# A change to a kernel

A Trainium2 kernel in raw Bass. Each change is traced through the code before it is run; then its result is given, and at the end why.

## The inputs

From the reference program:

~~~python
kernel_name = 'mk_lm_tower_d1_tok_ids1024_r4_2e9097'
~~~

The reference program's inputs, by name, type and shape:

~~~text
x: int32 [8, 512]
L0_tok_freqs: float32 [18]
L0_tok_W: float32 [256, 36]
L0_tok_b: float32 [256]
L0_tok_pad_embed: float32 [256]
L0_attn_w_qkv: float32 [768, 256]
L0_attn_w_out: float32 [256, 256]
L0_ffn_W_fc: float32 [1024, 256]
L0_ffn_ln_w: float32 [1024]
L0_ffn_ln_b: float32 [1024]
L0_ffn_W_proj: float32 [256, 1024]
~~~

## The kernel

This version passes the check below. Parts that the changes do not touch are left out, as marked.

~~~python
import concourse.bass as bass
from concourse import mybir
from contextlib import ExitStack
F32 = mybir.dt.float32
BF16 = mybir.dt.bfloat16
F16 = mybir.dt.float16
I32 = mybir.dt.int32
ALU = mybir.AluOpType
ACT = mybir.ActivationFunctionType
AX = mybir.AxisListType
P = 128
NSEQ, TILES = 8, 4
SEQ = TILES * P
D, HID = 256, 1024
HEADS, HD = 16, 16
GROUPS, GH = 4, 4
KD = D // P
HC = HID // P
NFREQ = 18
# ... lines 20 to 25 stand in the diff
LOOP = (2, 5)
LN_EPS = 1e-5
EPS = 1e-6
TWO_PI = 6.283185307179586
MAGIC = 1.5 * 2.0 ** 23
NEG = -1.0e30
PI_A = round(TWO_PI * 2 ** 9) / 2 ** 9
PI_B = round((TWO_PI - PI_A) * 2 ** 27) / 2 ** 27
PI_C = TWO_PI - PI_A - PI_B
MAX_CHUNKS = [(0, 0, 4), (1, 0, 2), (1, 2, 2)] + [(2, h, 1) for h in range(GH)] + [(3, h, 1) for h in range(GH)]
SCORE_CHUNKS = [(0, h, 1) for h in range(GH)] + [(1, h, 1) for h in range(GH)] + [(2, 0, 2), (2, 2, 2), (3, 0, 4)]
LAST_CHUNK = [3, 7, 9, 10]
# ... lines 38 to 43 stand in the diff
              + [(3, n) for n in ("zT2", "zT3", "zT4", "attn", "zT5", "zT6", "zT7")])
def within(s, lo, hi):
    return lo <= s <= hi if isinstance(s, int) else lo < hi
def early(s):
    return isinstance(s, int) and s < 0
# ... lines 49 to 59 left out
    at = s if isinstance(s, int) else LOOP[0]
# ... lines 61 to 66 left out
def score_fill(s, g):
    if isinstance(s, int):
        return TICKS * min(max(4 * s + g, 0), NT) + 2 * TILES * min(max(s - 1 + (g > 2), 0), NSEQ)
    return (TICKS * 4 + 2 * TILES) * s + (TICKS * g + 2 * TILES * (-1 + (g > 2)))
# ... lines 71 to 77 stand in the diff
        def pb(name):
            return ctx.enter_context(nc.psum_tensor(name, [P, 512], F32))
        def sem(name):
            return ctx.enter_context(nc.semaphore(name))
        feat_scr = nc.dram_tensor("feat_scr", [NSEQ, TILES, FEAT, P], F32, kind="Internal").ap()
        part_scr = nc.dram_tensor("part_scr", [NSEQ, 3, 4, P, SEQ], BF16, kind="Internal").ap()
        v_scr = nc.dram_tensor("v_scr", [NSEQ, P, TILES, HEADS, 2 * HD], F32, kind="Internal").ap()
        resid = sb("resid", [P, NSEQ, TILES, D], F32)
        v_stage = sb("v_stage", [P, TILES, HEADS, 2 * HD], F32)
        q_pack = sb("q_pack", [ROWS + MROWS, GROUPS, GH * SEQ], BF16)
        k_pack = sb("k_pack", [ROWS + MROWS, GROUPS, GH * SEQ], BF16)
        v_cur = sb("v_cur", [P, GROUPS, TILES, GH, 2 * HD], F32)
        probs = sb("probs", [P, P_LEN], F32)
        parts = [sb(f"parts{i}", [P, 4, SEQ], BF16) for i in range(3)]
        gelu = sb("gelu", [P, TILES, HID], F32)
        y_hi = sb("y_hi", [P, HC, SEQ], F16)
        y_lo = sb("y_lo", [P, HC, SEQ], F16)
        y_sb = sb("y_sb", [P, 2, SEQ], F32)
        w_qkv = sb("w_qkv", [P, KD, 3 * D], F32)
# ... lines 97 to 99 left out
        w_tok = sb("w_tok", [P, D], F32)
        feat_cur = sb("feat_cur", [P, 4, P], F32)
        cos_t = sb("cos_t", [P, TILES, 2, 64], F32)
        sin_t = sb("sin_t", [P, TILES, 2, 64], F32)
        ident = sb("ident", [P, P], F32)
        ident_b = sb("ident_b", [P, P], BF16)
        tri = sb("tri", [P, P], BF16)
# ... lines 107 to 110 left out
        roped = sb("roped", [P, 512], F32)
        rest = sb("rest", [P, 512], F32)
# ... lines 113 to 120 left out
        xn2 = sb("xn2", [P, TILES, D], F32)
# ... lines 122 to 129 left out
        half_pi = sb("half_pi", [P, 1], F32)
        ones = sb("ones", [P, P], F32)
        lnw_c, lnb_c, lnw_s = sb("lnw_c", [P, HC], F32), sb("lnb_c", [P, HC], F32), sb("lnw_s", [P, HC], F32)
        w_max, w_rmax = sb("w_max", [P, 1], F32), sb("w_rmax", [P, 1], F32)
        abs_sum, tau, ntau = sb("abs_sum", [P, 2], F32), sb("tau", [P, 2], F32), sb("ntau", [P, 2], F32)
        xi, xf, x2pi = sb("xi", [P, NT], I32), sb("xf", [P, NT], F32), sb("x2pi", [P, NT], F32)
        freq_sb = sb("freq_sb", [P, NFREQ], F32)
        feat = probs[:, 0:NT * FEAT].rearrange("p (j f) -> p j f", f=FEAT)
        trig = [probs[:, 1280 + 640 * i:1280 + 640 * i + NT * NFREQ].rearrange("p (j f) -> p j f", f=NFREQ) for i in range(6)]
# ... lines 139 to 146 stand in the diff
        pv_bank = pb("pv_bank")
# ... lines 148 to 157 stand in the diff
        embedded, resid_kept, ln1_hop = sem("embedded"), sem("resid_kept"), sem("ln1_hop")
        ln1_var, ln1_rstd, ln1_done = sem("ln1_var"), sem("ln1_rstd"), sem("ln1_done")
# ... lines 160 to 166 stand in the diff
        max_split, maxT_ps, maxT_sb = sem("max_split"), sem("maxT_ps"), sem("maxT_sb")
        rows_in = [sem(f"rows_in{g}") for g in range(4)]
        score_full, score_read, diag_done = sem("score_full"), sem("score_read"), sem("diag_done")
        pv_done, o_kept, den_hop, attn_done = sem("pv_done"), sem("o_kept"), sem("den_hop"), sem("attn_done")
        bank_full, bank_read = sem("bank_full"), sem("bank_read")
# ... lines 172 to 176 left out
        def wait(eng, s, n):
            if not isinstance(n, int) or n > 0:
                eng.wait_ge(s, n)
        def apart(eng, passed):
            eng.sem_inc(passed, 1)
        def walk(eng, step):
# ... lines 183 to 187 left out
                    step(s, g)
# ... lines 189 to 194 stand in the diff
            return (s, g + lead) if g + lead < 4 else (s + 1, g + lead - 4)
        block = ctx.enter_context(nc.Block())
        @block.sync
        def _(sp):
            sp.dma_start(xi[:, :], x).then_inc(x_in, 16)
            sp.dma_start(freq_sb[:, :], freqs).then_inc(x_in, 16)
            sp.dma_start(ident[:, :], ident_d).then_inc(w3_in, 16)
            sp.wait_ge(prologue_set, 1)
            sp.dma_start(w_tok[0:2 * NFREQ, :], tokw).then_inc(w3_in, 16)
            sp.dma_start(w_tok[2 * NFREQ:2 * NFREQ + 1, :], tokb).then_inc(w3_in, 16)
# ... lines 205 to 229 stand in the diff
                    half = slice((r % 2) * 64, (r % 2) * 64 + 64)
                    for side, pack in ((0, q_pack), (2, k_pack)):
                        src = part_scr[q, :, side + r // 2, half, :].rearrange("i (d h) t -> i d (h t)", h=GH)
# ... lines 233 to 237 left out
                        for a, b, view in views:
                            sp.dma_start(pack[a:b, r, :], view).then_inc(packs_in[r], 16)
                mq, mr = ahead(s, g, 1)
                if within(mq, 0, NSEQ - 1):
# ... lines 242 to 256 stand in the diff
        @block.gpsimd
# ... lines 258 to 263 stand in the diff
                pool.tensor_tensor(dst, src, m_half[:, 0:dst.shape[1]], ALU.pow).then_inc(rstd, 1)
            def low_part(s, c):
                if within(s, 1, NSEQ):
                    pool.wait_ge(y_hi_done, HC * (s - 1) + c + 1)
                    pool.tensor_tensor(y_lo[:, c, :], y_sb[:, 1, :], y_hi[:, c, :], ALU.subtract).then_inc(y_lo_odd, 1)
# ... lines 269 to 275 left out
            def step(s, g):
                T = 4 * s + g
# ... lines 278 to 280 left out
                if within(s if g else s - 1, 0, NSEQ - 1):
                    ps_, pg = (s, g - 1) if g else (s - 1, 3)
# ... lines 283 to 287 left out
                if early(s) and nxt:
# ... lines 289 to 294 stand in the diff
                    pool.wait_ge(rope_terms, n)
                    wait(pool, qkT_ps, n - 1)
                    pool.tensor_tensor(roped[:, :], rope_a[:, :], rope_b[:, :], ALU.add).then_inc(rope_done, 1)
# ... lines 298 to 305 left out
                if g == 1 and within(s, 1, NSEQ):
                    pool.wait_ge(ln2_done, 4 * s)
                    if isinstance(s, int) and s == 1:
# ... lines 309 to 318 stand in the diff
                    low_part(s, 7)
            pow_half(rs1[:, :], ve1[:, :], ln1_var, ln1_rstd, 1)
# ... lines 321 to 341 stand in the diff
                fill = score_fill_at(s, g) + i
                act.wait_ge(score_full, fill + 1)
                if i in (0, 4, 8, 10):
                    wait(act, pv_done, 4 * (T - 1) + kt + 1)
                a = P_OFF[kt] + h * n
                act.activation(probs[:, a:a + nh * n], score_bank[(g + i) % 2][:, 0:nh * n], ACT.Exp).then_inc(score_read, 1)
            def keep_residual(s, g, n):
                act.wait_ge(embedded, n)
                act.activation(resid[:, s + 2, g, :], embed_bank(s, g)[:, 0:D], ACT.Copy).then_inc(resid_kept, 1)
            def step(s, g):
                T = 4 * s + g
                n = T + 9
# ... lines 354 to 359 stand in the diff
                        act.wait_ge(score_full, fill + 1)
                        act.activation(gelu[:, b // 2, (b % 2) * 512:(b % 2) * 512 + 512],
                                       score_bank[b % 2][:, :], ACT.Gelu).then_inc(score_read, 1)
                for t in range(TICKS):
# ... lines 364 to 381 left out
                    if g == 1 and t in (8, 10) and outp:
                        i = (t - 8) // 2
                        act.wait_ge(bank_full, bank_use(s, g, f"xT{i}") + 1)
                        act.activation(x_hi[:, 2 * i:2 * i + 2, :, :].rearrange("p a c n -> p (a c n)"), out_bank[:, :], ACT.Copy).then_inc(x_hi_done, 1)
# ... lines 386 to 401 stand in the diff
        def _(dve):
            def hop(sm, n, instruction):
                instruction.then_inc(sm, 1)
                dve.wait_ge(sm, n)
# ... lines 406 to 420 left out
            def norm1(s, g, n):
                dve.wait_ge(ln1_rstd, n)
                wait(dve, xnT_ps, n - 1)
                dve.tensor_scalar(xn[:, :], resid[:, s + 2, g, :], mv1[:, 0:1], rs1[:, :], ALU.subtract, ALU.mult).then_inc(ln1_done, 1)
            def step(s, g):
                T = 4 * s + g
# ... lines 427 to 432 stand in the diff
                    dve.wait_ge(max_read, TICKS * (T + 2))
                    wait(dve, maxT_ps, T + 1)
# ... lines 435 to 457 left out
                    hop(bank_read, bank_use(0, 2, "bias") + 1, dve.tensor_copy(bias_row[:, :], out_bank[:, 0:D]))
                for t in range(TICKS):
# ... lines 460 to 468 left out
                    if g % 2 == 0 and t == 4 and within(s, 2, NSEQ + 1):
# ... lines 470 to 474 left out
                        dve.scalar_tensor_tensor(out_sb[:, i, :, :], out_bank[:, :].rearrange("p (t d) -> p t d", t=2), w_max[:, :],
# ... lines 476 to 487 stand in the diff
                        o = out_bank[:, :].rearrange("p (t h e) -> p t h e", t=TILES, h=GH)
                        hop(den_hop, T, dve.reciprocal(r_den[:, :, :], o[:, :, :, HD]))
                        dve.tensor_tensor(attn[:, :, pg * 64:pg * 64 + 64].rearrange("p t (h e) -> p t h e", h=GH), o[:, :, :, 0:HD],
                                          r_den[:, :, :].unsqueeze(3).broadcast_to([P, TILES, GH, HD]), ALU.mult).then_inc(bank_read, 1)
# ... lines 492 to 507 left out
                    if g == 1 and t == 5 and outp:
                        dve.wait_ge(ln2_rstd, s)
                        for u in range(TILES):
                            dve.tensor_scalar(xn2[:, u, :], resid[:, s - 1, u, :], mv2[:, u, 0:1], rs2[:, u:u + 1], ALU.subtract, ALU.mult).then_inc(ln2_done, 1)
                    if t == 5 and tile:
# ... lines 513 to 519 stand in the diff
                        dve.tensor_tensor(a4, x4, cos_t[:, g, :, :].unsqueeze(2).broadcast_to([P, 2, 4, 64]), ALU.mult)
                        dve.tensor_tensor(b4[:, :, :, 0:32], x4[:, :, :, 32:64], sin_t[:, g, :, 0:32].unsqueeze(2).broadcast_to([P, 2, 4, 32]), ALU.mult)
                        dve.tensor_tensor(b4[:, :, :, 32:64], x4[:, :, :, 0:32], sin_t[:, g, :, 32:64].unsqueeze(2).broadcast_to([P, 2, 4, 32]), ALU.mult).then_inc(rope_terms, 1)
# ... lines 523 to 526 left out
                    if (g, t - 1) in ZT_CHUNK and outp:
                        c = ZT_CHUNK[g, t - 1]
                        dve.wait_ge(bank_read, bank_use(s, g, f"zT{c}") + 1)
                        dve.tensor_copy(y_hi[:, c, :], y_sb[:, c % 2, :]).then_inc(y_hi_done, 1)
# ... lines 531 to 595 stand in the diff
        @block.tensor
# ... lines 597 to 607 stand in the diff
                return use
            def maximum_chunk(s, g, i, T):
                block_, h, nh = MAX_CHUNKS[i]
                q, r = ahead(s, g, 2)
                n = P * (block_ + 1)
# ... lines 613 to 619 stand in the diff
                    o = (h + j) * SEQ
                    pe.matmul(dst[:, j * n:(j + 1) * n], q_pack[0:ROWS, r, o + block_ * P:o + (block_ + 1) * P],
                              k_pack[0:ROWS, r, o:o + n], start=True, stop=False)
                    last = pe.matmul(dst[:, (j + 1) * n - P:(j + 1) * n], ident_b[:, :], tri[:, :], start=False, stop=True)
                last.then_inc(max_full, 1)
            def score_chunk(s, g, i, T):
                kt, h, nh = SCORE_CHUNKS[i]
# ... lines 627 to 632 stand in the diff
                    o = (h + j) * SEQ + kt * P
                    last = pe.matmul(dst[:, j * n:(j + 1) * n], k_pack[:, g, o:o + P], q_pack[:, g, o:o + n], start=True, stop=True)
                last.then_inc(score_full, 1)
# ... lines 636 to 658 left out
            def down_piece(s, g, t):
# ... lines 660 to 662 left out
                for c in range(t % 2 * HC // 2, (t % 2 + 1) * HC // 2):
                    if g == 0 and t < 2:
                        pe.wait_ge(y_lo_odd if c % 2 else y_lo_even, HC // 2 * (s - 2) + c // 2 + 1)
                    for k, y_part in enumerate((y_hi, y_lo)):
                        last = pe.matmul(out_bank[:, t // 2 * D:(t // 2 + 1) * D], y_part[:, c, u * P:(u + 1) * P], w_down[:, c, :],
                                         start=(c + k == 0), stop=(c + k == HC))
# ... lines 669 to 680 stand in the diff
                tile, score, outp = within(s, -2, NSEQ - 3), within(s, 0, NSEQ - 1), within(s, 1, NSEQ)
                nxt = within(ahead(s, g, 1)[0], -2, NSEQ - 3)
# ... lines 683 to 685 left out
                ps_, pg = (s, g - 1) if g else (s - 1, 3)
# ... lines 687 to 694 left out
                for t in range(TICKS):
# ... lines 696 to 720 left out
                    if t == 5 and before:
                        pe.wait_ge(o_kept, T)
                        bank(s, g, "attn")
# ... lines 724 to 735 stand in the diff
                        if c == 1:
                            last.then_inc(qk_ps, 1)
                    if t == 5 and tile:
                        wait(pe, rest_done, n - 1)
                        for c in range(KD):
                            last = pe.matmul(tile_bank[:, 0:D], xn_t[:, c * P:(c + 1) * P], w_qkv[:, c, 2 * D:3 * D], start=(c == 0), stop=(c == KD - 1))
# ... lines 742 to 760 left out
                    if g == 1 and t in (7, 9) and outp:
# ... lines 762 to 765 left out
                        for j in range(2):
                            for c in range(KD):
                                last = pe.transpose(out_bank[:, (2 * j + c) * P:(2 * j + c + 1) * P], xn2[:, 2 * i + j, c * P:(c + 1) * P], ident[:, :])
                        last.then_inc(bank_full, 1)
                    if (g, t) in ZT_CHUNK and outp:
# ... lines 771 to 773 left out
                        bank(s, g, f"zT{c}")
# ... lines 775 to 786 stand in the diff
                    pe.wait_ge(consts_set, 2)
# ... lines 788 to 801 stand in the diff
    import numpy as np
# ... lines 803 to 807 left out
    w_qkv = f(L0_attn_w_qkv)
    qk = [w_qkv[i * D:(i + 1) * D].reshape(GROUPS, GH, HD, D).transpose(0, 2, 1, 3).reshape(D, D) for i in range(2)]
    wqkv = np.concatenate(qk + [w_qkv[2 * D:]], axis=0).T
# ... lines 811 to 815 left out
        one = np.repeat(np.concatenate([a, b], axis=1), GH, axis=1)
        both = np.stack([one / np.float32(HD ** 0.5), one], axis=1)
        return lay(both.reshape(TILES, P, 2, 64).transpose(1, 0, 2, 3))
    arrays = dict(
        x=lay(f(x).reshape(NT, P).T), freqs=lay(np.broadcast_to(f(L0_tok_freqs), (P, NFREQ))),
        tokw=lay(f(L0_tok_W).T), tokb=lay(f(L0_tok_b).reshape(1, D)), tokpad=lay(f(L0_tok_pad_embed).reshape(1, D)),
# ... lines 822 to 828 stand in the diff
    layer_program(nc, *args, out)
    r = run_bass_kernel_spmd(nc, [{f"in_{k}": arrays[k] for k in INPUTS}], core_ids=[0])
    return r.results[0]["out"].reshape(NSEQ, SEQ, D)
~~~

## The check

Each version is built for the chip and then run in the instruction-level simulator with its race detector on. The run must end, and the outputs must be finite and agree with the reference within bounds. A version can fail by a data race, a semaphore race, a deadlock, NaN or inf, wrong values, a read of memory that it has not written, or a refusal by the build. The simulator fills memory that was never written with NaN and refuses most reads of bytes that still belong to an earlier tile.

## Change 1, to the kernel above

~~~diff
--- before.py
+++ after.py
@@ -20,6 +20,7 @@
 FEAT = 2 * NFREQ + 2
 NT = NSEQ * TILES
 TICKS = 11
+FIRST = 12
 SLOTS = 6
 ROWS = SLOTS * HD
 MROWS = 3
@@ -38,6 +39,9 @@
 P_OFF = [0, 4 * SEQ, 4 * SEQ + 4 * 384, 4 * SEQ + 4 * 384 + 4 * 256]
 P_LEN = 4 * (512 + 384 + 256 + 128)
 ZT_CHUNK = {(2, 7): 0, (2, 9): 1, (3, 0): 2, (3, 2): 3, (3, 3): 4, (3, 7): 5, (3, 8): 6, (3, 9): 7}
+FEAT_PARTS = [slice(0, FIRST), slice(FIRST, NT)]
+ANGLE_PIECES = 6
+LATE_FEATURES = {(-1, 2): (3, 4), (-1, 3): (5, 6, 7)}
 BANK_ORDER = ([(0, n) for n in ("down0", "attn", "attnT0", "attnT1", "proj0")]
               + [(1, n) for n in ("proj1", "attn", "gamma", "xT0", "xT1")]
               + [(2, n) for n in ("down1", "attn", "bias", "zT0", "zT1")]
@@ -71,7 +75,7 @@
 def score_fill_at(s, g):
     return score_fill(s, g) + (2 * TILES if g == 2 and within(s, 1, NSEQ) else 0)
 def layer_program(nc, x, freqs, tokw, tokb, tokpad, wqkv, wout, wfc, wproj, lnw, lnw_row, lnb,
-                  rope_cos, rope_sin, ident_d, ident_d_b, tri_d, out):
+                  rope_cos, rope_sin, ident_d, ident_d_b, tri_d, ones_d, out):
     with ExitStack() as ctx:
         def sb(name, shape, dt):
             return ctx.enter_context(nc.sbuf_tensor(name, shape, dt))
@@ -139,8 +143,8 @@
         feat_t = gelu[0:FEAT, :, :].rearrange("p t n -> p (t n)")
         wfc_f = y_hi[:, :, :].bitcast(F32).rearrange("p c n -> p (c n)").rearrange("p (c n) -> p c n", c=KD)
         wproj_f = y_lo[:, :, :].bitcast(F32).rearrange("p c n -> p (c n)").rearrange("p (c n) -> p c n", c=HC)
-        below = gelu[:, 0:2, :].rearrange("p t n -> p (t n)")
-        lnb_wide = gelu[:, 2, :].rearrange("p (c n) -> p c n", n=P)
+        below = y_sb[:, :, :].rearrange("p a n -> p (a n)").bitcast(F16)
+        lnb_wide = xn2[:, :, :].rearrange("p t d -> p (t d)").rearrange("p (c n) -> p c n", n=P)
         lnw_bc = attn_t[:, :, :].rearrange("p c n -> p (c n)")
         max_bank = [pb("max_bank0"), pb("max_bank1")]
         score_bank = [pb("score_bank0"), pb("score_bank1")]
@@ -148,10 +152,10 @@
         tile_bank = pb("tile_bank")
         qk_bank = pb("qk_bank")
         out_bank = pb("out_bank")
-        x_in, weights_in, w3_in = sem("x_in"), sem("weights_in"), sem("w3_in")
+        x_in, qkv_in, weights_in, w3_in = sem("x_in"), sem("qkv_in"), sem("weights_in"), sem("w3_in")
         consts_set, trig_hop, trig_ready, sines = sem("consts_set"), sem("trig_hop"), sem("trig_ready"), sem("sines")
         feat_ready, featT_ps, featT_sb, feat_out = sem("feat_ready"), sem("featT_ps"), sem("featT_sb"), sem("feat_out")
-        const_hop, abs_done, thresholds = sem("const_hop"), sem("abs_done"), sem("thresholds")
+        const_hop, abs_done, feat_zeroed, ones_set, ones_in = sem("const_hop"), sem("abs_done"), sem("feat_zeroed"), sem("ones_set"), sem("ones_in")
         dve_passed, pe_passed, pool_passed, sp_passed = sem("dve_passed"), sem("pe_passed"), sem("pool_passed"), sem("sp_passed")
         down_ready, prologue_set = sem("down_ready"), sem("prologue_set")
         feat_in = [sem(f"feat_in{g}") for g in range(4)]
@@ -160,7 +164,7 @@
         xnT_ps, xnT_sb, qk_ps, v_ps, v_kept = sem("xnT_ps"), sem("xnT_sb"), sem("qk_ps"), sem("v_ps"), sem("v_kept")
         rope_terms, rope_done, qkT_ps = sem("rope_terms"), sem("rope_done"), sem("qkT_ps")
         part_a, rest_done, part_b, part_c = sem("part_a"), sem("rest_done"), sem("part_b"), sem("part_c")
-        parts_out = sem("parts_out")
+        parts_out, v_out = sem("parts_out"), sem("v_out")
         packs_in = [sem(f"packs_in{g}") for g in range(4)]
         v_in = [sem(f"v_in{g}") for g in range(4)]
         max_full, max_read, max_hop = sem("max_full"), sem("max_read"), sem("max_hop")
@@ -189,6 +193,8 @@
             for s in range(LOOP[1], NSEQ + 2):
                 for g in range(4):
                     step(s, g)
+        def feature_bank(b):
+            return max_bank[b % 2] if b < FIRST // 4 else score_bank[b % 2]
         def embed_bank(s, g):
             return pv_bank if early(s if g else s - 1) else qk_bank
         def ahead(s, g, lead):
@@ -205,25 +211,25 @@
             sp.dma_start(w_tok[2 * NFREQ + 1:FEAT, :], tokpad).then_inc(w3_in, 16)
             sp.dma_start(ident_b[:, :], ident_d_b).then_inc(w3_in, 16)
             sp.dma_start(tri[:, :], tri_d).then_inc(w3_in, 16)
-            sp.wait_ge(featT_sb, NT // 4)
-            sp.wait_ge(thresholds, 1)
-            sp.dma_start(feat_scr.rearrange("s t f p -> f (s t) p"),
-                         feat_t.rearrange("f (j p) -> f j p", p=P)).then_inc(feat_out, 16)
-            sp.wait_ge(feat_out, 16)
+            sp.dma_start(k_pack[ROWS:ROWS + MROWS, :, :], ones_d).then_inc(ones_in, 16)
             def step(s, g):
                 T = 4 * s + g
                 fs, fg = ahead(s, g, 3)
-                if within(fs, -2, NSEQ - 3):
-                    wait(sp, embedded, T + 8)
+                if isinstance(s, int) and (s, g) == (0, 1):
+                    sp.wait_ge(featT_sb, NT // 4)
+                    sp.dma_start(feat_scr.rearrange("s t f p -> f (s t) p")[:, FIRST:, :],
+                                 feat_t.rearrange("f (j p) -> f j p", p=P)[:, FIRST:, :]).then_inc(feat_out, 16)
+                    sp.wait_ge(feat_out, 16)
+                    sp.wait_ge(feat_zeroed, 1)
+                if within(fs, 1, NSEQ - 3):
+                    sp.wait_ge(embedded, T + 8)
                     sp.dma_start(feat_cur[0:FEAT, fg, :], feat_scr[fs + 2, fg]).then_inc(feat_in[fg], 16)
                 if g == 0 and within(s, -1, NSEQ - 2):
-                    sp.wait_ge(part_c, 4 * (s + 2))
-                    for i in range(3):
-                        sp.dma_start(part_scr[s + 1, i].rearrange("c r t -> r c t"), parts[i][:, :, :]).then_inc(parts_out, 16)
-                    sp.dma_start(v_scr[s + 1], v_stage[:, :, :, :]).then_inc(parts_out, 16)
+                    sp.wait_ge(v_kept, 4 * (s + 2))
+                    sp.dma_start(v_scr[s + 1], v_stage[:, :, :, :]).then_inc(v_out, 16)
                 q, r = (s, 3) if g == 0 else (s + 1, g - 1)
                 if within(q, 0, NSEQ - 1):
-                    sp.wait_ge(parts_out, 64 * (q + 1))
+                    sp.wait_ge(parts_out, 48 * (q + 1))
                     apart(sp, sp_passed)
                     if within(q, 1, NSEQ):
                         sp.wait_ge(score_full, score_fill(s, g))
@@ -242,15 +248,19 @@
                     sp.wait_ge(maxT_sb, T + 2)
                     sp.dma_start(q_pack[ROWS:ROWS + MROWS, mr, :], max_rows[:, :]).then_inc(rows_in[mr], 16)
                 if within(q, 0, NSEQ - 1):
+                    sp.wait_ge(v_out, 16 * (q + 1))
+                    apart(sp, sp_passed)
                     if within(q, 1, NSEQ):
                         sp.wait_ge(pv_done, 4 * T)
                     sp.dma_start(v_cur[:, r, :, :, :], v_scr[q, :, :, r * GH:(r + 1) * GH, :]).then_inc(v_in[r], 16)
+                if g == 0 and within(s, -1, NSEQ - 2):
+                    sp.wait_ge(part_c, 4 * (s + 2))
+                    for i in range(3):
+                        sp.dma_start(part_scr[s + 1, i].rearrange("c r t -> r c t"), parts[i][:, :, :]).then_inc(parts_out, 16)
                 if g % 2 == 0 and within(s, 2, NSEQ + 1):
                     i = g // 2
                     sp.wait_ge(bank_read, bank_use(s, g, f"down{i}") + 1)
                     sp.dma_start(out[s - 2, 2 * i:2 * i + 2].rearrange("t p d -> p t d"), out_sb[:, i, :, :]).then_inc(stored[i], 16)
-            for i in range(3):
-                sp.dma_start(feat_cur[0:FEAT, i, :], feat_scr[0, i]).then_inc(feat_in[i], 16)
             walk(sp, step)
             for i in range(2):
                 sp.wait_ge(stored[i], 16 * NSEQ)
@@ -258,6 +268,7 @@
         def _(pool):
             pool.memset(m_half[:, :], -0.5).then_inc(consts_set, 1)
             pool.memset(ones[:, :], 1.0).then_inc(consts_set, 1)
+            pool.memset(v_stage[:, :, :, HD:2 * HD], 1.0).then_inc(ones_set, 1)
             pool.wait_ge(consts_set, 2)
             def pow_half(dst, src, var, rstd, n):
                 pool.wait_ge(var, n)
@@ -289,6 +300,11 @@
                     pow_half(rs1[:, :], ve1[:, :], ln1_var, ln1_rstd, n + 1)
                 if score:
                     diagonal(s, g, 0, T)
+                if within(s if g else s - 1, -2, NSEQ - 3):
+                    pg = (g - 1) % 4
+                    pool.wait_ge(part_b, n - 1)
+                    pool.tensor_tensor(parts[2][:, :, pg * P:(pg + 1) * P], rest[:, :].rearrange("p (c t) -> p c t", c=4),
+                                       parts[1][:, :, pg * P:(pg + 1) * P], ALU.subtract).then_inc(part_c, 1)
                 if g == 3:
                     low_part(s, 3)
                 if tile:
@@ -309,10 +325,6 @@
                         pool.wait_ge(bank_read, bank_use(0, 2, "bias") + 1)
                     r4 = resid[:, s - 1, :, :]
                     pool.tensor_tensor(r4, r4, bias_row[:, :].unsqueeze(1).broadcast_to([P, TILES, D]), ALU.add).then_inc(biased, 1)
-                if tile:
-                    pool.wait_ge(part_b, n)
-                    pool.tensor_tensor(parts[2][:, :, g * P:(g + 1) * P], rest[:, :].rearrange("p (c t) -> p c t", c=4),
-                                       parts[1][:, :, g * P:(g + 1) * P], ALU.subtract).then_inc(part_c, 1)
                 if g == 2:
                     low_part(s, 1)
                 if g == 3:
@@ -321,21 +333,26 @@
             walk(pool, step)
         @block.scalar
         def _(act):
-            act.dma_start(w_qkv[:, :, :], wqkv.rearrange("(c p) n -> p c n", p=P)).then_inc(weights_in, 16)
-            act.dma_start(cos_t[:, :, :, :], rope_cos).then_inc(weights_in, 16)
-            act.dma_start(sin_t[:, :, :, :], rope_sin).then_inc(weights_in, 16)
+            act.dma_start(w_qkv[:, :, :], wqkv.rearrange("(c p) n -> p c n", p=P)).then_inc(qkv_in, 16)
+            act.dma_start(cos_t[:, :, :, :], rope_cos).then_inc(qkv_in, 16)
+            act.dma_start(sin_t[:, :, :, :], rope_sin).then_inc(qkv_in, 16)
             act.dma_start(w_out[:, :, :], wout.rearrange("(c p) n -> p c n", p=P)).then_inc(weights_in, 16)
             act.dma_start(wfc_f, wfc.rearrange("(c p) n -> p c n", p=P)).then_inc(weights_in, 16)
             act.dma_start(wproj_f, wproj.rearrange("(c p) n -> p c n", p=P)).then_inc(weights_in, 16)
             act.dma_start(lnw_bc, lnw_row).then_inc(weights_in, 16)
             act.dma_start(lnw_c[:, :], lnw).then_inc(weights_in, 16)
             act.dma_start(lnb_c[:, :], lnb).then_inc(weights_in, 16)
-            act.wait_ge(trig_ready, 2)
-            act.activation(feat[:, :, 0:NFREQ], trig[0], ACT.Sin).then_inc(sines, 1)
-            act.activation(feat[:, :, NFREQ:2 * NFREQ], trig[5], ACT.Sin, bias=half_pi[:, :], scale=-1.0).then_inc(sines, 1)
-            for b in range(NT // 4):
+            def sine(part):
+                ts = FEAT_PARTS[part]
+                act.wait_ge(trig_ready, 2 * (part + 1))
+                act.activation(feat[:, ts, 0:NFREQ], trig[0][:, ts, :], ACT.Sin).then_inc(sines, 1)
+                act.activation(feat[:, ts, NFREQ:2 * NFREQ], trig[5][:, ts, :], ACT.Sin, bias=half_pi[:, :], scale=-1.0).then_inc(sines, 1)
+            def keep_features(b):
                 act.wait_ge(featT_ps, b + 1)
-                act.activation(feat_t[:, b * 512:(b + 1) * 512], max_bank[b % 2][0:FEAT, :], ACT.Copy).then_inc(featT_sb, 1)
+                act.activation(feat_t[:, b * 512:(b + 1) * 512], feature_bank(b)[0:FEAT, :], ACT.Copy).then_inc(featT_sb, 1)
+            sine(0)
+            for b in range(FIRST // 4):
+                keep_features(b)
             def exp_chunk(s, g, i, T):
                 kt, h, nh = SCORE_CHUNKS[i]
                 n = P * (TILES - kt)
@@ -354,6 +371,9 @@
                 tile, score, outp = within(s, -2, NSEQ - 3), within(s, 0, NSEQ - 1), within(s, 1, NSEQ)
                 nxt = within(ahead(s, g, 1)[0], -2, NSEQ - 3)
                 mq, mr = ahead(s, g, 1)
+                prev, pg = within(s if g else s - 1, -2, NSEQ - 3), (g - 1) % 4
+                if isinstance(s, int) and (s, g) == (-1, 2):
+                    sine(1)
                 if g == 2 and outp:
                     for b in range(2 * TILES):
                         fill = score_fill(s, g) + b
@@ -386,16 +406,26 @@
                     if t == 6 and tile:
                         act.wait_ge(v_ps, n)
                         if g == 0:
-                            wait(act, parts_out, 64 * (s + 2))
+                            wait(act, v_out, 16 * (s + 2))
+                        elif isinstance(n, int) and n == 2:
+                            act.wait_ge(ones_set, 1)
                         act.activation(v_stage[:, g, :, 0:HD], tile_bank[:, 0:D].rearrange("p (h e) -> p h e", e=HD), ACT.Copy).then_inc(v_kept, 1)
                     if (g, t) in ZT_CHUNK and outp:
                         c = ZT_CHUNK[g, t]
                         act.wait_ge(bank_full, bank_use(s, g, f"zT{c}") + 1)
                         wait(act, y_lo_odd if c % 2 else y_lo_even, HC // 2 * (s - 1) + c // 2)
                         act.activation(y_sb[:, c % 2, :], out_bank[:, :], ACT.Copy, scale=lnw_s[:, c:c + 1]).then_inc(bank_read, 1)
-                    if t == 9 and tile:
-                        act.wait_ge(qkT_ps, n)
-                        act.activation(parts[0][:, :, g * P:(g + 1) * P], tile_bank[:, :].rearrange("p (c t) -> p c t", c=4), ACT.Copy).then_inc(part_a, 1)
+                    if t == (3 if early(s) else 1) and prev:
+                        act.wait_ge(qkT_ps, n - 1)
+                        if g == 1:
+                            wait(act, parts_out, 48 * (s + 2))
+                        act.activation(parts[0][:, :, pg * P:(pg + 1) * P], tile_bank[:, :].rearrange("p (c t) -> p c t", c=4), ACT.Copy).then_inc(part_a, 1)
+                    if t == (5 if early(s) else 3) and prev:
+                        act.wait_ge(rest_done, n - 1)
+                        act.activation(parts[1][:, :, pg * P:(pg + 1) * P], rest[:, :].rearrange("p (c t) -> p c t", c=4), ACT.Copy).then_inc(part_b, 1)
+                if isinstance(s, int) and (s, g) in LATE_FEATURES:
+                    for b in LATE_FEATURES[s, g]:
+                        keep_features(b)
             keep_residual(-2, 0, 1)
             walk(act, step)
         @block.vector
@@ -427,6 +457,7 @@
                 n = T + 9
                 tile, outp = within(s, -2, NSEQ - 3), within(s, 1, NSEQ)
                 nxt = within(ahead(s, g, 1)[0], -2, NSEQ - 3)
+                prev, pg = within(s if g else s - 1, -2, NSEQ - 3), (g - 1) % 4
                 mq, mr = ahead(s, g, 1)
                 if within(mq, 0, NSEQ - 1):
                     k = 3 * (T + 1)
@@ -476,12 +507,17 @@
                                                  resid[:, s - 2, 2 * i:2 * i + 2, :], ALU.mult, ALU.add).then_inc(bank_read, 1)
                     if t == (6 if early(s) else 10) and nxt:
                         norm1(*ahead(s, g, 1), n + 1)
-                    if t == 10 and tile:
-                        dve.wait_ge(part_a, n)
-                        wait(dve, part_c, n - 1)
-                        hop(rest_done, n, dve.tensor_tensor(rest[:, :].rearrange("p (c t) -> p c t", c=4), tile_bank[:, :].rearrange("p (c t) -> p c t", c=4),
-                                                            parts[0][:, :, g * P:(g + 1) * P], ALU.subtract))
-                        dve.tensor_copy(parts[1][:, :, g * P:(g + 1) * P], rest[:, :].rearrange("p (c t) -> p c t", c=4)).then_inc(part_b, 1)
+                    if t == (3 if early(s) else 2) and prev:
+                        dve.wait_ge(part_a, n - 1)
+                        wait(dve, part_c, n - 2)
+                        dve.tensor_tensor(rest[:, :].rearrange("p (c t) -> p c t", c=4), tile_bank[:, :].rearrange("p (c t) -> p c t", c=4),
+                                          parts[0][:, :, pg * P:(pg + 1) * P], ALU.subtract).then_inc(rest_done, 1)
+                    if isinstance(s, int) and t == 7 and -8 <= T < -8 + ANGLE_PIECES:
+                        angles(1, T + 8)
+                    if isinstance(s, int) and (s, g, t) == (-1, 2, 1):
+                        finish_features(1)
+                    if isinstance(s, int):
+                        constants(s, g, t)
                     if t == 6 and within(s if g else s - 1, 0, NSEQ - 1):
                         pg = (g - 1) % 4
                         dve.wait_ge(bank_full, bank_use(s, g, "attn") + 1)
@@ -513,7 +549,7 @@
                         dve.wait_ge(qk_ps, n)
                         wait(dve, rope_done, n - 1)
                         if isinstance(n, int) and n == 1:
-                            dve.wait_ge(weights_in, 16 * 9)
+                            dve.wait_ge(qkv_in, 16 * 3)
                         x4 = qk_bank[:, :].rearrange("p (a b e) -> p a b e", a=2, b=4)
                         a4 = rope_a[:, :].rearrange("p (a b e) -> p a b e", a=2, b=4)
                         b4 = rope_b[:, :].rearrange("p (a b e) -> p a b e", a=2, b=4)
@@ -531,65 +567,86 @@
                         if c % 2 == 0:
                             dve.wait_ge(y_hi_done, HC * (s - 1) + c + 1)
                             dve.tensor_tensor(y_lo[:, c, :], y_sb[:, 0, :], y_hi[:, c, :], ALU.subtract).then_inc(y_lo_even, 1)
-                if isinstance(s, int) and s == 0:
-                    constants(g)
-            def constants(g):
-                if g == 0:
-                    wf, wp = wfc_f.rearrange("p c n -> p (c n)"), wproj_f.rearrange("p c n -> p (c n)")
+            def constants(s, g, t):
+                wf, wp = wfc_f.rearrange("p c n -> p (c n)"), wproj_f.rearrange("p c n -> p (c n)")
+                if (s, g, t) == (-1, 2, 6):
+                    dve.wait_ge(weights_in, 16 * 6)
                     dve.tensor_reduce(out=abs_sum[:, 0:1], in_=wf, axis=AX.X, op=ALU.add, apply_absolute_value=True)
+                if (s, g, t) == (-1, 3, 4):
                     dve.tensor_reduce(out=abs_sum[:, 1:2], in_=wp, axis=AX.X, op=ALU.add, apply_absolute_value=True).then_inc(abs_done, 1)
+                if (s, g, t) == (0, 0, 3):
                     hop(const_hop, 2, dve.tensor_reduce(out=w_max[:, :], in_=lnw_bc, axis=AX.X, op=ALU.max, apply_absolute_value=True))
                     hop(const_hop, 3, dve.tensor_scalar(w_max[:, :], w_max[:, :], 1e-30, None, ALU.max))
                     hop(const_hop, 4, dve.reciprocal(w_rmax[:, :], w_max[:, :]))
                     dve.tensor_scalar(lnw_s[:, :], lnw_c[:, :], w_rmax[:, :], None, ALU.mult)
+                if (s, g, t) == (0, 0, 8):
                     dve.tensor_copy(lnb_wide, lnb_c[:, :].unsqueeze(2).broadcast_to([P, HC, P])).then_inc(down_ready, 1)
-                if g == 1:
+                if (s, g, t) == (0, 2, 0):
                     dve.wait_ge(bank_full, bank_use(0, 1, "gamma") + 1)
                     n_w = float(D * HID)
                     hop(const_hop, 5, dve.tensor_scalar(tau[:, :], out_bank[:, 0:2], 0.5 / n_w, 0.5 * EPS, ALU.mult, ALU.add))
                     hop(bank_read, bank_use(0, 1, "gamma") + 1, dve.tensor_scalar(ntau[:, :], out_bank[:, 0:2], -0.5 / n_w, -0.5 * EPS, ALU.mult, ALU.add))
-                if g in (1, 2):
-                    i = g - 1
-                    w = (wfc_f, wproj_f)[i].rearrange("p c n -> p (c n)")
-                    hop(const_hop, 6 + 2 * i, dve.tensor_scalar(below, w, ntau[:, i:i + 1], None, ALU.is_lt))
-                    hop(const_hop, 7 + 2 * i, dve.scalar_tensor_tensor(w, w, tau[:, i:i + 1], below, ALU.is_gt, ALU.subtract))
+                if (s, g) == (0, 2) and t in (1, 2, 4):
+                    ternary(1, (1, 2, 4).index(t))
+                if (s, g) == (0, 3) and t in (1, 2, 4):
+                    ternary(0, (1, 2, 4).index(t))
+            def ternary(i, piece):
+                w = (wfc_f, wproj_f)[i].rearrange("p c n -> p (c n)")
+                if piece == 0:
+                    dve.tensor_scalar(below, w, ntau[:, i:i + 1], None, ALU.is_lt).then_inc(const_hop, 1)
+                if piece == 1:
+                    dve.wait_ge(const_hop, 8 - 2 * i)
+                    dve.scalar_tensor_tensor(w, w, tau[:, i:i + 1], below, ALU.is_gt, ALU.subtract).then_inc(const_hop, 1)
+                if piece == 2:
+                    dve.wait_ge(const_hop, 9 - 2 * i)
                     dve.tensor_copy((w_up, w_down)[i][:, :, :].rearrange("p c n -> p (c n)"), w).then_inc(down_ready, 1)
-            def angles():
-                k = [0]
+            trig_hops = [0]
+            def angles(part, piece):
                 def th(instruction):
-                    k[0] += 1
-                    hop(trig_hop, k[0], instruction)
-                A, t1, kk, kh, kl, rr = trig
-                dve.wait_ge(x_in, 32)
-                th(dve.tensor_copy(xf[:, :], xi[:, :]))
-                dve.tensor_scalar(feat[:, :, 2 * NFREQ], xf[:, :], 0.5, None, ALU.is_gt)
-                dve.tensor_scalar(feat[:, :, 2 * NFREQ + 1], xf[:, :], 0.5, None, ALU.is_lt)
-                th(dve.tensor_scalar(x2pi[:, :], xf[:, :], 1.0, TWO_PI, ALU.max, ALU.mult))
-                th(dve.tensor_tensor(A, x2pi[:, :].unsqueeze(2).broadcast_to([P, NT, NFREQ]),
-                                     freq_sb[:, :].unsqueeze(1).broadcast_to([P, NT, NFREQ]), ALU.mult))
-                th(dve.tensor_scalar(t1, A, 1.0 / TWO_PI, None, ALU.mult))
-                th(dve.tensor_scalar(kk, t1, MAGIC, MAGIC, ALU.add, ALU.subtract))
-                th(dve.tensor_scalar(kh, kk, MAGIC * 2048, MAGIC * 2048, ALU.add, ALU.subtract))
-                th(dve.tensor_tensor(kl, kk, kh, ALU.subtract))
-                th(dve.scalar_tensor_tensor(rr, kh, -PI_A, A, ALU.mult, ALU.add))
-                th(dve.scalar_tensor_tensor(A, kl, -PI_A, rr, ALU.mult, ALU.add))
-                th(dve.scalar_tensor_tensor(rr, kh, -PI_B, A, ALU.mult, ALU.add))
-                th(dve.scalar_tensor_tensor(A, kl, -PI_B, rr, ALU.mult, ALU.add))
-                th(dve.scalar_tensor_tensor(rr, kk, -PI_C, A, ALU.mult, ALU.add))
-                th(dve.tensor_scalar(t1, rr, 1.0 / TWO_PI, None, ALU.mult))
-                th(dve.tensor_scalar(kk, t1, MAGIC, MAGIC, ALU.add, ALU.subtract))
-                th(dve.scalar_tensor_tensor(t1, kk, -TWO_PI, rr, ALU.mult, ALU.add))
-                dve.tensor_scalar(A, t1, 3.1415925, -3.1415925, ALU.min, ALU.max).then_inc(trig_ready, 1)
-                dve.scalar_tensor_tensor(rr, t1, -1.0, t1, ALU.mult, ALU.max).then_inc(trig_ready, 1)
-                dve.wait_ge(sines, 2)
-                f36 = feat[:, :, 0:2 * NFREQ]
-                dve.tensor_tensor(f36, f36, feat[:, :, 2 * NFREQ].unsqueeze(2).broadcast_to([P, NT, 2 * NFREQ]), ALU.mult).then_inc(feat_ready, 1)
+                    trig_hops[0] += 1
+                    hop(trig_hop, trig_hops[0], instruction)
+                ts = FEAT_PARTS[part]
+                nts = ts.stop - ts.start
+                A, t1, kk, kh, kl, rr = [x[:, ts, :] for x in trig]
+                if piece == 0:
+                    if part == 0:
+                        dve.wait_ge(x_in, 32)
+                        th(dve.tensor_copy(xf[:, :], xi[:, :]))
+                        dve.tensor_scalar(feat[:, :, 2 * NFREQ], xf[:, :], 0.5, None, ALU.is_gt)
+                        dve.tensor_scalar(feat[:, :, 2 * NFREQ + 1], xf[:, :], 0.5, None, ALU.is_lt)
+                        th(dve.tensor_scalar(x2pi[:, :], xf[:, :], 1.0, TWO_PI, ALU.max, ALU.mult))
+                    th(dve.tensor_tensor(A, x2pi[:, ts].unsqueeze(2).broadcast_to([P, nts, NFREQ]),
+                                         freq_sb[:, :].unsqueeze(1).broadcast_to([P, nts, NFREQ]), ALU.mult))
+                    th(dve.tensor_scalar(t1, A, 1.0 / TWO_PI, None, ALU.mult))
+                    th(dve.tensor_scalar(kk, t1, MAGIC, MAGIC, ALU.add, ALU.subtract))
+                if piece == 1:
+                    th(dve.tensor_scalar(kh, kk, MAGIC * 2048, MAGIC * 2048, ALU.add, ALU.subtract))
+                    th(dve.tensor_tensor(kl, kk, kh, ALU.subtract))
+                    th(dve.scalar_tensor_tensor(rr, kh, -PI_A, A, ALU.mult, ALU.add))
+                if piece == 2:
+                    th(dve.scalar_tensor_tensor(A, kl, -PI_A, rr, ALU.mult, ALU.add))
+                    th(dve.scalar_tensor_tensor(rr, kh, -PI_B, A, ALU.mult, ALU.add))
+                if piece == 3:
+                    th(dve.scalar_tensor_tensor(A, kl, -PI_B, rr, ALU.mult, ALU.add))
+                    th(dve.scalar_tensor_tensor(rr, kk, -PI_C, A, ALU.mult, ALU.add))
+                if piece == 4:
+                    th(dve.tensor_scalar(t1, rr, 1.0 / TWO_PI, None, ALU.mult))
+                    th(dve.tensor_scalar(kk, t1, MAGIC, MAGIC, ALU.add, ALU.subtract))
+                    th(dve.scalar_tensor_tensor(t1, kk, -TWO_PI, rr, ALU.mult, ALU.add))
+                if piece == 5:
+                    dve.tensor_scalar(A, t1, 3.1415925, -3.1415925, ALU.min, ALU.max).then_inc(trig_ready, 1)
+                    dve.scalar_tensor_tensor(rr, t1, -1.0, t1, ALU.mult, ALU.max).then_inc(trig_ready, 1)
+            def finish_features(part):
+                ts = FEAT_PARTS[part]
+                dve.wait_ge(sines, 2 * (part + 1))
+                f36 = feat[:, ts, 0:2 * NFREQ]
+                dve.tensor_tensor(f36, f36, feat[:, ts, 2 * NFREQ].unsqueeze(2).broadcast_to([P, ts.stop - ts.start, 2 * NFREQ]), ALU.mult).then_inc(feat_ready, 1)
             dve.memset(half_pi[:, :], TWO_PI / 4).then_inc(const_hop, 1)
             dve.memset(w_tok[:, :], 0.0).then_inc(prologue_set, 1)
-            dve.memset(feat_cur[:, :, :], 0.0).then_inc(thresholds, 1)
-            dve.memset(k_pack[ROWS:ROWS + MROWS, :, :], 1.0)
-            dve.memset(v_stage[:, :, :, HD:2 * HD], 1.0).then_inc(thresholds, 1)
-            angles()
+            for piece in range(ANGLE_PIECES):
+                angles(0, piece)
+            dve.memset(feat_cur[:, :, :], 0.0).then_inc(feat_zeroed, 1)
+            finish_features(0)
             norm1_variance(-2, 0, 1)
             norm1(-2, 0, 1)
             walk(dve, step)
@@ -597,11 +654,13 @@
         def _(pe):
             pe.wait_ge(w3_in, 16 * 6)
             pe.wait_ge(feat_ready, 1)
-            for b in range(NT // 4):
+            def turn_features(b):
                 wait(pe, featT_sb, b - 1)
                 for j in range(4):
-                    last = pe.transpose(max_bank[b % 2][0:FEAT, j * P:(j + 1) * P], feat[:, 4 * b + j, :], ident[:, :])
+                    last = pe.transpose(feature_bank(b)[0:FEAT, j * P:(j + 1) * P], feat[:, 4 * b + j, :], ident[:, :])
                 last.then_inc(featT_ps, 1)
+            for b in range(FIRST // 4):
+                turn_features(b)
             def bank(s, g, name):
                 use = bank_use(s, g, name)
                 wait(pe, bank_read, use)
@@ -613,7 +672,6 @@
                 use = TICKS * (T + 2) + i
                 if i == 0:
                     pe.wait_ge(packs_in[r], 96 * (q + 1))
-                    pe.wait_ge(thresholds, 2)
                 wait(pe, max_read, use - 1)
                 dst = max_bank[(g + i) % 2]
                 for j in range(nh):
@@ -627,6 +685,9 @@
                 n = P * (TILES - kt)
                 if i == 0:
                     pe.wait_ge(rows_in[g], 16 * (s + 1))
+                    if isinstance(s, int) and T == 0:
+                        pe.wait_ge(ones_in, 16)
+                        pe.wait_ge(featT_sb, NT // 4)
                 wait(pe, score_read, score_fill_at(s, g) + i - 1)
                 dst = score_bank[(g + i) % 2]
                 for j in range(nh):
@@ -669,12 +730,17 @@
                 if t == 3:
                     last.then_inc(bank_full, 1)
             def embed(s, g, n):
-                pe.wait_ge(feat_in[g], 16 * (s + 3))
+                if early(s - 1):
+                    pe.wait_ge(featT_sb, n // 4 + (n % 4 > 0))
+                    x_t, w = feat_t[:, (n - 1) * P:n * P], w_tok[0:FEAT, :]
+                else:
+                    pe.wait_ge(feat_in[g], 16 * s)
+                    x_t, w = feat_cur[:, g, :], w_tok[:, :]
                 if embed_bank(s, g) is qk_bank:
                     pe.wait_ge(rope_terms, n - 1)
                 else:
                     wait(pe, resid_kept, n - 1)
-                pe.matmul(embed_bank(s, g)[:, 0:D], feat_cur[:, g, :], w_tok[:, :], start=True, stop=True).then_inc(embedded, 1)
+                pe.matmul(embed_bank(s, g)[:, 0:D], x_t, w, start=True, stop=True).then_inc(embedded, 1)
             def step(s, g):
                 T = 4 * s + g
                 n = T + 9
@@ -724,12 +790,18 @@
                         for u in range(TILES):
                             last = pe.transpose(out_bank[:, u * P:(u + 1) * P], o_sb[:, u * P:(u + 1) * P], ident[:, :])
                         last.then_inc(bank_full, 1)
+                    if t == (2 if early(s) else 0) and within(s if g else s - 1, -2, NSEQ - 3):
+                        pe.wait_ge(rope_done, n - 1)
+                        pe.wait_ge(v_kept, n - 1)
+                        for c in range(4):
+                            last = pe.transpose(tile_bank[:, c * P:(c + 1) * P], roped[:, c * P:(c + 1) * P], ident[:, :])
+                        last.then_inc(qkT_ps, 1)
                     if t in (3, 4) and tile:
                         c = t - 3
                         if c == 0:
                             pe.wait_ge(xnT_sb, n)
                             if isinstance(n, int) and n == 1:
-                                pe.wait_ge(weights_in, 16 * 9)
+                                pe.wait_ge(qkv_in, 16 * 3)
                             if within(mq, 0, NSEQ - 1):
                                 pe.wait_ge(maxT_sb, T + 2)
                         last = pe.matmul(qk_bank[:, :], xn_t[:, c * P:(c + 1) * P], w_qkv[:, c, 0:2 * D], start=(c == 0), stop=(c == KD - 1))
@@ -775,12 +847,11 @@
                         for u in range(TILES):
                             last = pe.transpose(out_bank[:, u * P:(u + 1) * P], gelu[:, u, c * P:(c + 1) * P], ident[:, :])
                         last.then_inc(bank_full, 1)
-                    if t == 8 and tile:
-                        pe.wait_ge(rope_done, n)
-                        pe.wait_ge(v_kept, n)
-                        for c in range(4):
-                            last = pe.transpose(tile_bank[:, c * P:(c + 1) * P], roped[:, c * P:(c + 1) * P], ident[:, :])
-                        last.then_inc(qkT_ps, 1)
+                if isinstance(s, int) and (s, g) in LATE_FEATURES:
+                    if (s, g) == (-1, 2):
+                        pe.wait_ge(feat_ready, 2)
+                    for b in LATE_FEATURES[s, g]:
+                        turn_features(b)
                 if isinstance(s, int) and s == 0 and g == 1:
                     bank(s, 1, "gamma")
                     pe.wait_ge(abs_done, 1)
@@ -788,14 +859,14 @@
                     pe.matmul(out_bank[:, 0:2], ones[:, :], abs_sum[:, :], start=True, stop=True).then_inc(bank_full, 1)
                 if isinstance(s, int) and s == 0 and g == 2:
                     bank(s, 2, "bias")
-                    pe.wait_ge(down_ready, 3)
+                    pe.wait_ge(down_ready, 2)
                     for c in range(HC):
                         last = pe.matmul(out_bank[:, 0:D], lnb_wide[:, c, :], wproj_f[:, c, :], start=(c == 0), stop=(c == HC - 1))
                     last.then_inc(bank_full, 1)
             embed(-2, 0, 1)
             walk(pe, step)
 INPUTS = ["x", "freqs", "tokw", "tokb", "tokpad", "wqkv", "wout", "wfc", "wproj", "lnw", "lnw_row", "lnb",
-          "rope_cos", "rope_sin", "ident", "ident_b", "tri"]
+          "rope_cos", "rope_sin", "ident", "ident_b", "tri", "ones_rows"]
 def kernel(x, L0_tok_freqs, L0_tok_W, L0_tok_b, L0_tok_pad_embed, L0_attn_w_qkv, L0_attn_w_out,
            L0_ffn_W_fc, L0_ffn_ln_w, L0_ffn_ln_b, L0_ffn_W_proj):
     import ml_dtypes
@@ -822,7 +893,8 @@
         wqkv=lay(wqkv), wout=lay(f(L0_attn_w_out).T), wfc=lay(f(L0_ffn_W_fc).T), wproj=lay(f(L0_ffn_W_proj).T),
         lnw=lay(f(L0_ffn_ln_w).reshape(HC, P).T), lnw_row=lay(np.broadcast_to(f(L0_ffn_ln_w), (P, HID))), lnb=lay(f(L0_ffn_ln_b).reshape(HC, P).T),
         rope_cos=table(c, c), rope_sin=table(-s, s), ident=np.eye(P, dtype=np.float32), ident_b=np.eye(P, dtype=bf16),
-        tri=(np.triu(np.ones((P, P), np.float32), 1) * np.float32(NEG)).astype(bf16))
+        tri=(np.triu(np.ones((P, P), np.float32), 1) * np.float32(NEG)).astype(bf16),
+        ones_rows=np.ones((MROWS, GROUPS, GH * SEQ), bf16))
     nc = bacc.Bacc("TRN2", target_bir_lowering=False, num_devices=1)
     args = [nc.dram_tensor(f"in_{k}", arrays[k].shape, mybir.dt.from_np(arrays[k].dtype), kind="ExternalInput").ap() for k in INPUTS]
     out = nc.dram_tensor("out", (NSEQ, TILES, P, D), F32, kind="ExternalOutput").ap()
~~~

### Trace

1. The diff, hunk by hunk.
- Constants: FIRST=12, FEAT_PARTS, ANGLE_PIECES, LATE_FEATURES.
- `below` moves from gelu to y_sb as F16; `lnb_wide` moves from gelu to xn2.
- Semaphores: qkv_in, feat_zeroed, ones_set, ones_in and v_out are added; thresholds goes.
- `feature_bank`: max_bank for b<3, score_bank after.
- SP: k_pack ones come by DMA; the feat_scr store covers tiles 12..31 at (0,1); feat_cur loads start at fs=1; the v_scr store gets v_out; the parts store moves to the end of the step.
- Pool: ones into v_stage; parts[2] one step later.
- ACT: sines and feature copies split; parts[0] and parts[1] of the previous tile.
- DVE: `rest` one step later; angles, constants and ternary in pieces.
- PE: late transposes, embed from feat_t, qkT one step later, bias waits for down_ready 2.
- Host: ones_rows, also added to INPUTS.

2. Shapes. y_sb holds 2*512 F32 = 1024 words, so 2048 F16. `w` is KD*HID = 2*1024 = 2048, or HC*D = 8*256 = 2048. `below` fits, and 0/1 is exact in F16. xn2 holds 4*256 = 1024 = HC*128, which fits `lnb_wide`. ones_rows is [3,4,2048] bf16, the shape of `k_pack[ROWS:ROWS+MROWS]`. All agree.

3. First features. DVE runs pieces 0..5 of part 0 in the old operation order, with `trig_hops[0]` continuing its count over both parts. ACT `sine(0)` waits trig_ready 2, `finish_features(0)` waits sines 2, and PE waits feat_ready 1. PE turns b=0,1,2 into max_bank 0,1,0; b=2 waits featT_sb 1, so ACT has read b=0. Embed n=1 waits featT_sb 1; n=4 waits 1; n=5 waits 2; n=12 waits 3. Tiles 0..11 are exactly s=-2..0, where `early(s - 1)` holds. Operands `feat_t[:, (n-1)*P:n*P]` and `w_tok[0:FEAT,:]` both start at partition 0 with 38 rows. Sound.

4. Late features: can they deadlock? `angles(1, T+8)` runs at t=7 for T=-8..-3, that is (-2,0) to (-1,1). ACT enters (-1,2) with `sine(1)` waiting trig_ready 4, given at DVE (-1,1,7). Of ACT, DVE before that needs only work up to (-1,1), such as part_a at t=3. `finish_features(1)` at DVE (-1,2,1) waits sines 4, which ACT gives at the head of the same step. PE waits feat_ready 2 only at the end of (-1,2), and ACT copies b=3,4 at its own end. b=5 waits featT_sb 4. No cycle closes.

5. Does score_bank or probs get reused too early? At T=0 PE waits featT_sb 8 before the first score chunk, so every ACT read of score_bank is over. Exp writes probs over feat and trig only after score_full; each feat transpose finished before its featT_ps. max_bank[0] is rewritten at (-1,2); PE has by then waited v_kept, which ACT increments after `keep_features(2)` in its strict FIFO. Closed.

6. feat_cur. The first load is at SP (0,1): ahead 3 gives (1,0), reading feat_scr[3,0] = tile 12, the first tile stored, after `sp.wait_ge(feat_out, 16)`. feat_zeroed is waited there too, so the zero rows precede PE's 128-row read. PE waits feat_in[g] 16*s = 16 at s=1, matching the first load of each g. Reuse: tile index T+3 overwrites T-1, whose n is T+8, the value waited on `embedded`. Counts match.

7. The delayed qkT chain for tile n-1 in step n: PE t=2 (early) or 0 waits rope_done n-1 and v_kept n-1. ACT t=3/1 waits qkT_ps n-1, then part_a. DVE t=3/2 waits part_a n-1 and part_c n-2, then rest_done. ACT t=5/3 waits rest_done, then part_b. Pool waits part_b n-1, then part_c. PE's v matmul at t=5 waits rest_done n-1 before reusing tile_bank, and rest_done comes after both readers. `rest` is rewritten after part_c n-2, which itself followed ACT's part_b read. Pool's rope n waits qkT_ps n-1 before overwriting roped.
Could the omitted xnT transpose use tile_bank? Its lines are left out; nothing printed puts it there, and the rest_done wait stands on the v matmul.

8. Pool order: does parts[2], now ahead of low_part and rope, block? At g=3, parts[2] needs ACT t=3. ACT's zT4 at (3,3) needs y_lo_even of c=2, made by DVE at t=1; low_part(3) is needed only by zT5 at t=7. Rope n needs DVE t=5. diagonal 0 needs exps only, and no printed wait in that chain leads back to part_c n-1. Free of a cycle as printed.

9. Stores. parts_out rises 48 per sequence, issued at the end of SP (s,0) after part_c 4*(s+2). At s=-1 that is 4, reached by Pool in (-1,0). SP (-1,1), q=0, waits 48: fits. ACT's `if g == 1` wait is 48*(s+2): s=-2 none, s=-1 48, as issued. v_out is 16 per sequence; ACT at (-1,0), t=6 waits 16, which SP issues near the start of (-1,0) after v_kept 4. SP reads v_scr after 16*(q+1). Middle trip s=3: stores for sequence 4, parts_out 240 = 48*5 and v_out 80 = 16*5. Last: at (6,0) `prev` holds through s-1=5, so part_c reaches 32 = 4*8. Each wait is for a full total, with no later group in flight, as the Trainium skill's DMA page requires.

10. Ones. Pool's memset covers columns HD:2*HD, disjoint from ACT's 0:HD. ACT waits ones_set at n=2, before v_kept 4 lets the v_scr DMA go. The k_pack ones are waited with ones_in 16 at T=0; maximum_chunk reads only 0:ROWS.

11. Constants. const_hop: half_pi 1, lnw 2..4, tau 5, ternary(1) 6 and 7, ternary(0) 8 and 9. The waits 8-2*i and 9-2*i give 6,7 and 8,9. down_ready: lnb_wide 1, wproj 2, wfc 3, so bias waiting 2 has both operands. w_up, ready at (0,3,4), precedes DVE's attn bank_read at (0,3,6), which PE must pass in s=1. weights_in now has six DMAs and qkv_in three; the waits 96 and 48 match. w_out has no direct wait, but DVE passed 96 at (-1,2,6) and PE later waits on DVE. y_sb and xn2 get their normal writers only at s=1, after those chains.

12. Same-engine reads: the Trainium skill's VectorE page warns that the drain does not order a read after a write. tau, ntau, w_max, w_rmax, below and the trig values each sit behind a hop or const_hop wait. `rest` is no longer read by DVE. Closed.

13. Weighing: the riskiest new access is the reuse of tile_bank by the delayed qkT; `wait(pe, rest_done, n - 1)` and `pe.wait_ge(v_kept, n - 1)` close it. The next is score_bank holding late features, closed by `pe.wait_ge(featT_sb, NT // 4)`. No fault was met in the printed lines; what remains is the left-out lines. The forecast is a pass.

Verdict before the run: it passes the check (chance of passing: 82 in 100).

### Result

The version passed the check.

## Why change 1 passed

A near version failed with a data race:

~~~text
RaceCondition: Serialization hazard (Pool instruction with Q7 core 6 writing SBUF partitions 96-111 then Pool instruction with Q7 core 0 writing SBUF partitions 96-111): the earlier instruction is Pool instruction #7 and engine Pool is only synchronized with Pool instructions through #6 when the current instruction issues; two Q7 cores both reading, or both writing, the same 16 SBUF partitions at the same time can corrupt data and hang the Pool engine (seen on trn2 hardware). Make the Pool engine wait for the earlier instruction's completion before it issues the current one.
Earlier instruction:
[cut]
~~~

From that version to this one (the hunks that bear on the fault; 4 others are left out):

~~~diff
--- before.py
+++ after.py
@@ -212,4 +212,5 @@
             sp.dma_start(ident_b[:, :], ident_d_b).then_inc(w3_in, 16)
             sp.dma_start(tri[:, :], tri_d).then_inc(w3_in, 16)
+            sp.dma_start(k_pack[ROWS:ROWS + MROWS, :, :], ones_d).then_inc(ones_in, 16)
             def step(s, g):
                 T = 4 * s + g
@@ -329,5 +330,4 @@
                 if g == 3:
                     low_part(s, 7)
-            pool.memset(k_pack[ROWS:ROWS + MROWS, :, :], 1.0).then_inc(ones_set, 1)
             pow_half(rs1[:, :], ve1[:, :], ln1_var, ln1_rstd, 1)
             walk(pool, step)
@@ -687,5 +687,5 @@
                     pe.wait_ge(rows_in[g], 16 * (s + 1))
                     if isinstance(s, int) and T == 0:
-                        pe.wait_ge(ones_set, 2)
+                        pe.wait_ge(ones_in, 16)
                         pe.wait_ge(featT_sb, NT // 4)
                 wait(pe, score_read, score_fill_at(s, g) + i - 1)
~~~

The easiest place to break was the new home of the ones in `k_pack[ROWS:ROWS + MROWS, :, :]`. `ROWS` is 6 * 16 = 96, so a Pool memset there starts at partition 96 and its Q7 core 0 covers 96-111. The full-height memset of `v_stage` starts at partition 0, where core 6 covers 96-111.

The near version issued `pool.memset(k_pack[ROWS:ROWS + MROWS, :, :], 1.0)` when Pool had waited only for `consts_set` 2. That count covers the memsets of `m_half` and `ones`, not the later `v_stage` memset. The message says Pool is synchronized only through #6; its #7 is likely the `v_stage` memset, since the cut message does not name the buffer. Its rule decides the case: two cores both writing the same 16 partitions must be separated by a wait for completion. The different tensors do not matter.

Here `sp.dma_start(k_pack[ROWS:ROWS + MROWS, :, :], ones_d).then_inc(ones_in, 16)` takes that write off Pool. PE takes `pe.wait_ge(ones_in, 16)` before the first score chunk, the first printed reader of those rows. The next Pool instruction after the unwaited `v_stage` memset is the `pow_half` on `rs1[:, :]`, which starts at partition 0, so each partition stays with the same core.

On a chip. No chip run of this version is shown, and a pass in the simulator leaves that open.

The trace in hindsight. The forecast was right. Step 10 came nearest: it closed "ones_in 16 at T=0", but did not ask which Q7 cores serve a Pool write, nor what follows the unwaited `v_stage` memset. The risk the near run exposes was thus met by count, not by its cause.

Step 8 is false in "low_part(3) is needed only by zT5 at t=7": `down_piece` also waits on `y_lo_odd`, for c = 3 at 4 * (s - 2) + 2. The absence of a cycle there stands. Step 9 is false in "with no later group in flight": at g == 0 SP has just issued the store of `v_scr[s + 1]` on `v_out` when it waits for 16 * (s + 1). No harm follows, because SP already passed that same count at (s - 1, 1), before that store was issued. The slot, semaphore and shape counts in the other steps recount correctly.

Steps 7 and 8 rested partly on left-out lines, the xnT transpose and further waits. The simulator pass settles those doubts for the check only.

To carry over. When a memset of a few high partitions moves between engines, check on Pool which Q7 core, counted from the operand's start partition, serves them, and whether Pool has waited for every earlier Pool instruction in which another core touched the same 16 partitions.
